# A change to a kernel

A Trainium2 kernel in raw Bass. Each change is traced through the code before it is run; then its result is given, and at the end why.

## The inputs

The reference program's inputs, by name, type and shape:

~~~text
x: float32 [3125, 128]
src: int32 [103125]
dst: int32 [103125]
edge_attr_32: float32 [103125, 32]
edge_weight: float32 [103125]
L0_gnn_W: float32 [32, 128]
L0_gnn_b: float32 [32]
L0_gnn_att_src: float32 [4, 32]
L0_gnn_att_dst: float32 [4, 32]
L2_gnn_w_in: float32 [128, 64]
L2_gnn_b_in: float32 [64]
L2_gnn_w_f1: float32 [32, 64]
L2_gnn_b_f1: float32 [64]
L2_gnn_w_f2: float32 [64, 64]
L2_gnn_b_f2: float32 [64]
L2_gnn_w_o1: float32 [64, 128]
L2_gnn_b_o1: float32 [128]
L2_gnn_w_o2: float32 [128, 128]
L2_gnn_b_o2: float32 [128]
L3_gnn_WQ: float32 [128, 128]
L3_gnn_bQ: float32 [128]
L3_gnn_WK: float32 [128, 128]
L3_gnn_bK: float32 [128]
L3_gnn_WV: float32 [128, 128]
L3_gnn_bV: float32 [128]
L3_gnn_WO: float32 [128, 128]
L3_gnn_bO: float32 [128]
L3_gnn_W1: float32 [128, 128]
L3_gnn_b1: float32 [128]
L3_gnn_W2: float32 [128, 128]
L3_gnn_b2: float32 [128]
L3_gnn_ln1_g: float32 [128]
L3_gnn_ln1_b: float32 [128]
L3_gnn_ln2_g: float32 [128]
L3_gnn_ln2_b: float32 [128]
~~~

## The kernel

This version passes the check below. Parts that the changes do not touch are left out, as marked.

~~~python
from contextlib import ExitStack
import math
import concourse.bass as bass
from concourse import mybir
F32 = mybir.dt.float32
BF16 = mybir.dt.bfloat16
F16 = mybir.dt.float16
I16 = mybir.dt.int16
I32 = mybir.dt.int32
U32 = mybir.dt.uint32
ALU = mybir.AluOpType
ACT = mybir.ActivationFunctionType
# ... lines 13 to 17 left out
P = 128
N = 3125
D = 128
# ... lines 21 to 23 left out
NP = NCH * CH
# ... lines 25 to 28 left out
TILES = -(-E // P)
LASTE = E - (TILES - 1) * P
G = 13
BODY = 2 * G
ITERS = TILES // BODY
IB = -(-TILES // P)
H0 = 4
O0 = 32
R = 32
F2 = 64
NH = 8
HD = D // NH
SUB = 4
SUBS = [(k, min(SUB, G - k)) for k in range(0, G, SUB)]
NSUB = len(SUBS)
BODY_SUBS = [(b, s, k0, kn) for b in range(2) for s, (k0, kn) in enumerate(SUBS)]
# ... lines 45 to 51 left out
WIN = 64
BPSUM = 512
FAR = 10000.0
CREDIT = BODY
# ... lines 56 to 77 left out
def build(nc, t, out):
    ctx = ExitStack()
    with ctx:
        def sb(name, shape, dt):
            return ctx.enter_context(nc.sbuf_tensor(name, shape, dt))
        def sem(name):
            return ctx.enter_context(nc.semaphore(name))
        tab_a = nc.dram_tensor("tab_a", (NP, 2 * H0), F32).ap()
        tab_w = nc.dram_tensor("tab_w", (NP, O0 + H0), F32).ap()
        tab_h = nc.dram_tensor("tab_h", (NP, D), F32).ap()
        tab_2 = nc.dram_tensor("tab_2", (NP, F2), F32).ap()
        tab_q = nc.dram_tensor("tab_q", (NP, D), F32).ap()
# ... lines 90 to 93 left out
        small = ctx.enter_context(nc.psum_tensor("small", [P, 512], F32))
# ... lines 95 to 98 left out
        va = sb("va", [P, NP], F32)
# ... lines 100 to 102 left out
        EC = IB * P
# ... lines 104 to 111 left out
        ga = sb("ga", [P, 2, G, 2 * D], F32)
        gb = sb("gb", [P, 2, G, D], F32)
        msg = sb("msg", [P, G * D], F32)
# ... lines 115 to 125 left out
        key_a = sb("key_a", [P, EC], BF16)
        key_b = sb("key_b", [P, EC], BF16)
        win_off = sb("win_off", [1, 2 * TILES], I16)
        covered = sb("covered", [1, 1], I32)
        iota_w = sb("iota_w", [P, WIN], BF16)
        wtmp = ga[:, 0, 0, 0:8 * IB].rearrange("p (j b) -> p j b", b=IB)
        NG = 2 * ITERS
# ... lines 133 to 145 left out
        attrT, hid, hid_r, hid_e = ([v[0:rows_, n * SUB * P:(n + 1) * SUB * P] for v in (va, vb)]
                                    for n, rows_ in enumerate((R, F2, F2, F2)))
        mrows = cnt[:, 0:2 * G * ROWM].rearrange("p (a k f) -> p a k f", a=2, f=ROWM)
        before = cnt[:, 2 * G * ROWM:2 * G * ROWM + P]
# ... lines 150 to 159 left out
        srows = ga[:, :, :, :].rearrange("p a k f -> p a (k f)")[:, :, 0:G * ROWM].rearrange("p a (k f) -> p a k f", f=ROWM)
# ... lines 161 to 165 left out
        def onehot_wins(b):
            return oh_flat[:, b * G * 2 * WIN:(b + 1) * G * 2 * WIN].rearrange("p (k w n) -> p k w n", w=2, n=WIN)
        def onehot_win(b, w):
            return onehot_wins(b)[:, :, w, :]
        def onehot_blks(b, w):
            return oh_flat[:, (b * 2 + w) * G * NB:(b * 2 + w + 1) * G * NB].rearrange("p (k n) -> p k n", n=NB)
        def onehot_grp(slot):
            return oh_flat[:, slot * G * P:(slot + 1) * G * P].rearrange("p (k n) -> p k n", n=P)
        ohT = va[:, 0:G * P]
        ohT_m = [hT[:, n * SUB * P:(n + 1) * SUB * P] for n in range(4)]
# ... lines 176 to 181 stand in the diff
            return acc[:, 6, :].bitcast(BF16)[:, n * SUB * P:(n + 1) * SUB * P]
        iota_i = vb[:, :].bitcast(I32)
        iota_h = sb("iota_h", [P, NP], F16)
        ident = sb("ident", [P, P], F32)
        avg = sb("avg", [P, P], F32)
# ... lines 187 to 202 left out
        w_in = sb("w_in", [D, F2], F32)
        w_f1 = sb("w_f1", [R, F2], F32)
        w_f2 = sb("w_f2", [F2, F2], F32)
        w_o1 = sb("w_o1", [2 * F2, D], F32)
# ... lines 207 to 209 left out
        rows = sb("rows", [1, O0 + 2 * F2 + 3 * D], F32)
        ROW = {}
        at = 0
        for name, width in (("L0_gnn_b", O0), ("L2_gnn_b_in", F2), ("L2_gnn_b_f2", F2),
                            ("L3_gnn_bQ", D), ("L3_gnn_bK", D), ("L3_gnn_bV", D)):
            ROW[name] = rows[0:1, at:at + width]
            at += width
# ... lines 217 to 230 left out
        const_v = sem("const_v")
        cov_ready = sem("cov_ready")
        win_step = sem("win_step")
        win_dma = sem("win_dma")
        z_part = sem("z_part")
# ... lines 236 to 241 stand in the diff
        flt_T = sem("flt_T")
        flt_Tc = sem("flt_Tc")
        flt_h = sem("flt_h")
        flt_abs = sem("flt_abs")
        flt_exp = sem("flt_exp")
# ... lines 247 to 259 left out
        def e4h_at(tile):
            return heads(ed[:, bass.ds(tile * H0, G * H0)])
        def exp_group(b):
            return parts[:, b, 0, 0:G * 3 * H0].rearrange("p (k h) -> p k h", k=G)
        def msg_wide(b):
            return msg[:, :].rearrange("p (k f) -> p k f", f=D)
        def msg_narrow(b):
            return srows[:, b, :, 0:F2]
        def res_of(m):
            f = m.shape[2]
            return res[:, 0:G * f].rearrange("p (k f) -> p k f", f=f)
        def parts_wide(b):
            return [parts[:, b, s, :].rearrange("p (k f) -> p k f", f=D) for s in range(3)]
        def parts_narrow(b):
            both = parts[:, b, 0, :].rearrange("p (k f) -> p k f", f=D)
            return [both[:, :, 0:F2], both[:, :, F2:D], parts[:, b, 1, 0:G * F2].rearrange("p (k f) -> p k f", f=F2)]
        class Pass:
            def __init__(self, q, gathers=True, parts=True, local=False, scores=0, scatters=True, loads=False):
                if scatters:
                    self.oh_ready = sem(f"oh_ready_{q}")
                    self.oh_used = sem(f"oh_used_{q}")
# ... lines 281 to 286 left out
                if parts:
                    self.msg = sem(f"msg_{q}")
                    self.part1 = sem(f"part1_{q}")
                    self.rest1 = sem(f"rest1_{q}")
                    self.part2 = sem(f"part2_{q}")
                if scores:
                    self.score = [sem(f"score{n}_{q}") for n in range(scores)]
                    self.weight = sem(f"weight_{q}")
                if local:
                    self.rows_in = [sem(f"rows_in0_{q}"), sem(f"rows_in1_{q}")]
                    self.rows_used = sem(f"rows_used_{q}")
                    self.turned = sem(f"turned_{q}")
                    self.turned_sb = sem(f"turned_sb_{q}")
# ... lines 300 to 302 left out
        pA = Pass("A", parts=False, local=True)
# ... lines 304 to 306 left out
        pM = Pass("M", parts=False, scatters=False, local=True)
        pE = Pass("E", gathers=False, loads=True)
        pF = Pass("F", scores=4, local=True)
        GRP_A, GRP_M, GRP_F = 0, NG, 2 * NG
# ... lines 311 to 320 left out
        loads = [(tabs[:, 0:FULL, :], xv[0:FULL * NB, :].rearrange("(b p) f -> p b f", p=NB)),
# ... lines 322 to 325 left out
                 (w_o1[0:F2, :], t["L2_gnn_w_o1"]), (w_o1[F2:2 * F2, :], t["L2_gnn_w_o1"]),
                 (w_o2[:, :], t["L2_gnn_w_o2"])]
        loads += [(wsq[:, n, :], t["L3_gnn_" + name]) for n, name in enumerate(SQ)]
# ... lines 329 to 333 left out
        def _(sp):
# ... lines 335 to 338 left out
            last = TILES - 1 - whole
            for name, staged, after, pads in (("dst", stage_i, None, 2), ("src", stage_i, "dst_f", 3),
# ... lines 341 to 347 left out
                sp.dma_start(staged[0:last, IB - 1, :], v[whole * P:(whole + last) * P].rearrange("(r e) -> r e", e=P))\
                    .then_inc(idx_loaded, 16)
                sp.dma_start(staged[last:last + 1, IB - 1, 0:LASTE],
                             v[(whole + last) * P:E].rearrange("(r e) -> r e", r=1)).then_inc(idx_loaded, 16)
# ... lines 352 to 355 left out
            def store(table, width, stage, c0=0):
                sp.wait_ge(node_step, AT[stage])
                sp.dma_start(dram_tab(table)[:, :, c0:c0 + width], tabs[:, :, 0:width]).then_inc(tab_done, 16)
            def window_bases(i):
                _, bases = nc.values_load_multi_w_load_instructions(
# ... lines 361 to 380 stand in the diff
            begin(sp, "filters")
            av = t["edge_attr_32"]
            def attributes(b, first, edges):
                if b == 0:
                    sp.dma_start(gb[:, b, :, 0:R], av[bass.ds(first, G * P), :].rearrange("(k e) f -> e k f", e=P))\
                        .then_inc(attr_in[b], 16)
                else:
                    sp.dma_start(gb[:, b, 0:G - 1, 0:R],
                                 av[bass.ds(first, (G - 1) * P), :].rearrange("(k e) f -> e k f", e=P))\
                        .then_inc(attr_in[b], 16)
                    sp.dma_start(gb[0:edges, b, G - 1, 0:R], av[bass.ds(first + (G - 1) * P, edges), :])\
                        .then_inc(attr_in[b], 16)
# ... lines 393 to 399 stand in the diff
                    rows(0, b, bases)
                with sp.Fori(1, ITERS - 1) as i:
                    bases = window_bases(i) if local else None
                    for b in range(2):
                        sp.wait_ge(attr_used, i * 2 + (b - 1))
                        attributes(b, i * (BODY * P) + b * GE, P)
                        rows(i, b, bases)
                bases = window_bases(ITERS - 1) if local else None
                for b in range(2):
                    sp.wait_ge(attr_used, (ITERS - 1) * 2 + b - 1)
                    attributes(b, (ITERS - 1) * BODY * P + b * GE, LASTE)
                    rows(ITERS - 1, b, bases)
# ... lines 412 to 419 left out
            with sp.Fori(0, ITERS) as i:
                for b in range(2):
                    sp.wait_ge(pE.taken, i * 2 + (b + 1))
                    sp.dma_start(srows[:, b, :, :].rearrange("p k f -> p (k f)"),
                                 tab_m[bass.ds(i * (BODY * P) + b * GE, GE), :].rearrange("(p k) f -> p (k f)", k=G))\
                        .then_inc(pE.gathered[b], 16)
            store(tab_q, D, f"tq_cp{LASTQ}")
            store(tab_kv, D, f"tk_cp{LASTQ}", 0)
# ... lines 428 to 434 stand in the diff
            sp.dma_start(out[FULL * NB:N, :], tabs[0:REST, FULL, :]).then_inc(out_done, 16)
            sp.wait_ge(out_done, 32)
        @block.gpsimd
        def _(pool):
# ... lines 439 to 456 left out
            def gather(q, tables):
                pool.sem_inc(q.taken, 2)
                with pool.Fori(0, ITERS) as i:
                    for b in range(2):
                        pool.wait_ge(q.taken, i * 2 + (b + 1))
                        pool.nop(nofuse=True)
                        for table, idx, staged, buf, width in tables:
                            nc.gpsimd.tensor_copy(staged[:, b, :], idx[:, bass.ds(i * BODY + b * G, G)])\
# ... lines 465 to 467 left out
                        for k in range(G):
                            for table, idx, staged, buf, width in tables:
                                nc.gpsimd.indirect_dma_start(
                                    buf[:, b, k, 0:width], None, table[:, :],
# ... lines 472 to 496 left out
            def fetch(i, b, staged):
                pool.wait_ge(pM.taken, i * 2 + (b + 1))
                pool.nop(nofuse=True)
                nc.gpsimd.tensor_copy(idx_a[:, b, :], dst_idx[:, bass.ds(i * BODY + b * G, G)])\
                    .then_inc(pM.idx_staged, 1)
                pool.wait_ge(pM.idx_staged, staged)
                pool.nop(nofuse=True)
                for k in range(G):
                    nc.gpsimd.indirect_dma_start(
                        ga[:, b, k, 0:F2], None, tab_2[:, :],
                        bass.IndirectOffsetOnAxis(ap=idx_a[:, b, k:k + 1].bitcast(U32), axis=0))\
                        .then_inc(pM.gathered[b], 16)
            def send(i, b, staged):
                pool.wait_ge(rows_made, i * 2 + (b + 1))
                pool.nop(nofuse=True)
                nc.gpsimd.tensor_copy(place_g[:, b, :], place_i[:, bass.ds(i * BODY + b * G, G)])\
                    .then_inc(pM.idx_staged, 1)
                pool.wait_ge(pM.idx_staged, staged)
# ... lines 515 to 520 left out
            pool.sem_inc(pM.taken, 2)
# ... lines 522 to 536 left out
            pool.sem_inc(pE.taken, 2)
# ... lines 538 to 545 left out
        def _(act):
# ... lines 547 to 552 left out
            def table(n, width, done):
# ... lines 554 to 559 left out
            def turn_copy(q, i, b, s):
                k0, k1 = (0, WB) if s == 0 else (WB, G)
                act.wait_ge(q.turned, i * 4 + (b * 2 + s + 1))
                act.wait_ge(q.rows_used, i * 2 + (b + 2))
                nc.scalar.activation(ohT[:, k0 * P:k1 * P], small_bf()[:, 0:(k1 - k0) * P], ACT.Copy)\
                    .then_inc(q.turned_sb, 1)
            def split(q, i, b, source, widths):
                g1 = i * 2 + (b + 1)
                first, second = widths(b)[0:2]
                act.wait_ge(q.msg, g1)
                act.wait_ge(q.oh_used, i * BODY + (b * G + CREDIT - G))
                nc.scalar.activation(first, source(b), ACT.Copy).then_inc(q.part1, 1)
                act.wait_ge(q.rest1, g1)
                nc.scalar.activation(second, res_of(source(b)), ACT.Copy).then_inc(q.part2, 1)
# ... lines 574 to 589 left out
            with act.Fori(0, ITERS) as i:
                for b in range(2):
                    act.wait_ge(pB.oh_used, i * BODY + (b * G + CREDIT - G))
                    act.nop(nofuse=True)
                    nc.scalar.activation(exp_group(b), exp_parts[:, bass.ds(i * BODY + b * G, G), :], ACT.Copy)\
                        .then_inc(pB.part3, 1)
            stage("den_cp", nodes(va[0:3 * H0, :]), acc[0:3 * H0, :, 0:CH], ACT.Copy)
            begin(act, "passC")
            with act.Fori(0, ITERS) as i:
                for b in range(2):
                    split(pC, i, b, msg_wide, parts_wide)
            layernorm("ln1")
            table("th", D, 2)
            begin(act, "passD")
            with act.Fori(0, ITERS) as i:
                for b in range(2):
                    act.wait_ge(pD.gathered[b], pD.have_rows(i))
                    act.wait_ge(pD.oh_used, i * BODY + (b * G + CREDIT - G))
                    nc.scalar.activation(parts_wide(b)[0], ga[:, b, :, 0:D], ACT.Copy).then_inc(pD.part1, 1)
                    act.wait_ge(pD.rest1, i * 2 + (b + 1))
                    nc.scalar.activation(parts_wide(b)[1], res_of(msg_wide(b)), ACT.Copy).then_inc(pD.part2, 1)
            layernorm("ln2")
            table("t2", F2, 3)
            begin(act, "filters")
            def attr_copy(i, n, local):
                k = sub_at(i, n)[1][3]
                act.wait_ge(flt_T, i * len(BODY_SUBS) + (n + 1))
                if local:
                    nc.scalar.activation(ohT_m[n % 4][:, 0:k * P], turned_m(n % 2)[:, 0:k * P], ACT.Copy)
                nc.scalar.activation(attrT[n % 2][:, 0:k * P], acc[0:R, n % 2, 0:k * P], ACT.Copy).then_inc(flt_Tc, 1)
            def filters(i, last, local):
                for n, (b, s, k0, k) in enumerate(BODY_SUBS):
                    n1 = i * len(BODY_SUBS) + (n + 1)
                    relu, e = hid_r[n % 2][:, 0:k * P], hid_e[n % 2][:, 0:k * P]
                    act.wait_ge(flt_h, n1)
# ... lines 625 to 636 stand in the diff
                with act.Fori(0, ITERS - 1) as i:
                    filters(i, False, local)
                filters(ITERS - 1, True, local)
            with act.If(act.value_load(covered[0:1, 0:1], min_val=0, max_val=1)):
                all_filters(True)
# ... lines 642 to 644 left out
            with act.Fori(0, ITERS) as i:
                for b in range(2):
                    act.wait_ge(pE.gathered[b], (i + 1) * 16)
                    act.wait_ge(pE.oh_used, i * BODY + (b * G + CREDIT - G))
                    nc.scalar.activation(parts_narrow(b)[0], msg_narrow(b), ACT.Copy).then_inc(pE.part1, 1)
                    act.wait_ge(pE.rest1, i * 2 + (b + 1))
                    nc.scalar.activation(parts_narrow(b)[1], res_of(msg_narrow(b)), ACT.Copy).then_inc(pE.part2, 1)
            stage("agg_cp", nodes(va[:, :]), acc[:, :, 0:CH], ACT.Copy)
            b_o1 = col("L2_gnn_b_o1")
            stage("o1_relu", nodes(va[:, :]), acc[:, :, 0:CH], ACT.Relu, bias=b_o1)
            stage("o1_abs", nodes(vb[:, :]), acc[:, :, 0:CH], ACT.Abs, bias=b_o1)
            stage("o1_exp", vb[:, :], vb[:, :], ACT.Exp, scale=-1.0)
            stage("o1_ln", vb[:, :], vb[:, :], ACT.Ln, bias=1.0)
            layernorm("ln3")
            table("tq", D, 4)
# ... lines 660 to 676 stand in the diff
            with act.Else():
                with act.Fori(0, ITERS) as i:
                    edges_F(i, False, False)
            layernorm("ln4")
            stage("w1_relu", nodes(va[:, :]), acc[:, :, 0:CH], ACT.Relu, bias=col("L3_gnn_b1"))
            layernorm("ln5")
            table("fin", D, 7)
        @block.vector
# ... lines 685 to 695 stand in the diff
            def onehots(q, i, b, key):
                for k in range(G):
                    onehot_tile(q, i, b * G + k, key)
            def onehot_tile(q, i, n, key):
                dve.wait_ge(q.oh_used, i * BODY + (n - 1 + CREDIT))
                nc.vector.tensor_scalar(onehot[:, n % 2, :], iota_h[:, :], key[:, bass.ds(i * BODY + n, 1)], None,
                                        ALU.is_equal).then_inc(q.oh_ready, 1)
            def both_ways(run):
                dve.wait_ge(cov_ready, 1)
                with dve.If(dve.value_load(covered[0:1, 0:1], min_val=0, max_val=1)):
# ... lines 706 to 718 stand in the diff
                begin(dve, f"{n}_recip")
                step(nc.vector.reciprocal(vb[:, :], vb[:, :]))
                begin(dve, f"{n}_out")
                if relu:
                    step(nc.vector.scalar_tensor_tensor(out=hT[:, :], in0=va[:, :], scalar=0.0, in1=vb[:, :],
                                                        op0=ALU.max, op1=ALU.mult))
                else:
                    step(nc.vector.tensor_tensor(hT[:, :], va[:, :], vb[:, :], ALU.mult))
            def windows():
# ... lines 728 to 732 left out
                first, last, ca, cb, lim, base_a, base_b, off = (wtmp[:, j, :] for j in range(8))
                ka, kb = (v[:, 0:EC].rearrange("p (b e) -> p b e", e=P) for v in (va, vb))
                def each(x):
                    return x.unsqueeze(2).broadcast_to([P, IB, P])
# ... lines 737 to 739 left out
                link(nc.vector.tensor_reduce(first, ka, AXX, ALU.min))
                link(nc.vector.tensor_reduce(last, stage_f[:, :, :], AXX, ALU.max))
                for node, chunk in ((first, ca), (last, cb)):
# ... lines 743 to 746 left out
                link(nc.vector.tensor_scalar(lim, ca, float(CH), float(CH - WIN), ALU.mult, ALU.add))
                link(nc.vector.tensor_tensor(base_a, first, lim, ALU.min))
                link(nc.vector.tensor_scalar(lim, cb, float(CH), None, ALU.mult))
                link(nc.vector.scalar_tensor_tensor(out=base_b, in0=last, scalar=1.0 - WIN, in1=lim,
                                                    op0=ALU.add, op1=ALU.max))
                for w, (chunk, base) in enumerate(((ca, base_a), (cb, base_b))):
                    link(nc.vector.scalar_tensor_tensor(out=off, in0=chunk, scalar=float(BPSUM - CH), in1=base,
# ... lines 754 to 766 left out
            def groups():
# ... lines 768 to 790 left out
                dve.sem_inc(node_step, 1)
            def onehots_grp(before, i, b, slot):
                g1 = i * 2 + (b + 1 + before)
                nc.vector.tensor_scalar(grp_key[:, :], dst_key[:, bass.ds(i * BODY + b * G, G)],
                                        grp_base[:, bass.ds(i * 2 + b, 1)], None, ALU.subtract).then_inc(grp_keyed, 1)
                dve.wait_ge(grp_keyed, g1)
                nc.vector.tensor_tensor(onehot_grp(slot), iota_h[:, 0:P].unsqueeze(1).broadcast_to([P, G, P]),
                                        grp_key[:, :].unsqueeze(2).broadcast_to([P, G, P]), ALU.is_equal)\
                    .then_inc(grp_hot, 1)
                dve.wait_ge(grp_hot, g1)
# ... lines 801 to 843 left out
            def edges_A():
                with dve.Fori(0, ITERS) as i:
                    for b in range(2):
                        onehots_grp(GRP_A, i, b, 2)
                        onehots_win(pA, i, b)
                        dve.wait_ge(pA.gathered[b], pA.have_rows(i))
                        dve.wait_ge(pA.local, i * 2 + (b + 1))
                        dve.nop(nofuse=True)
                        nc.vector.tensor_tensor(e4h_at(i * BODY + b * G), ga[:, b, :, 0:H0], heads(small[:, 0:G * H0]),
                                                ALU.add).then_inc(pA.taken, 1)
            def edges_A_all():
                with dve.Fori(0, ITERS) as i:
                    for b in range(2):
                        dve.wait_ge(pA.gathered[b], pA.have_rows(i, 2))
                        dve.nop(nofuse=True)
                        nc.vector.tensor_tensor(e4h_at(i * BODY + b * G), ga[:, b, :, 0:H0], gb[:, b, :, H0:2 * H0],
                                                ALU.add).then_inc(pA.taken, 1)
# ... lines 861 to 888 left out
            def edges_C(targets):
                with dve.Fori(0, ITERS) as i:
                    for b in range(2):
                        g1 = i * 2 + (b + 1)
                        dve.wait_ge(pC.gathered[b], pC.have_rows(i))
                        dve.nop(nofuse=True)
                        nc.vector.tensor_tensor(alpha[:, :].rearrange("p (k h) -> p k h", h=H0), e4h_at(i * BODY + b * G),
                                                ga[:, b, :, O0:O0 + H0], ALU.mult).then_inc(pC.weight, 1)
                        dve.wait_ge(pC.weight, g1)
                        dve.nop(nofuse=True)
                        nc.vector.tensor_tensor(
# ... lines 900 to 902 left out
                            ALU.mult).then_inc(pC.msg, 1)
                        dve.wait_ge(pC.msg, g1)
                        dve.sem_inc(pC.taken, 1)
# ... lines 906 to 912 left out
            def edges_D(targets):
                with dve.Fori(0, ITERS) as i:
                    for b in range(2):
                        g1 = i * 2 + (b + 1)
                        first, second, third = parts_wide(b)
                        dve.wait_ge(pD.part1, g1)
                        nc.vector.tensor_tensor(res_of(msg_wide(b)), ga[:, b, :, 0:D], first, ALU.subtract)\
                            .then_inc(pD.rest1, 1)
                        dve.wait_ge(pD.part2, g1)
                        dve.sem_inc(pD.taken, 1)
                        nc.vector.tensor_tensor(third, res_of(msg_wide(b)), second, ALU.subtract).then_inc(pD.part3, 1)
                        dve.wait_ge(pD.part3, g1)
# ... lines 925 to 989 left out
            def messages(i, first, last, local):
                for b in range(2):
# ... lines 992 to 995 left out
                    for s, (k0, kn) in enumerate(SUBS):
                        n1 = i * (2 * NSUB) + (b * NSUB + s + 1)
                        if local and s == 1 and not (last and b == 1):
                            onehots_grp(GRP_M, i + b, 1 - b, 1 - b)
                        dve.wait_ge(flt_ln, n1)
                        nc.vector.scalar_tensor_tensor(
                            out=hid[s % 2][:, 0:kn * P], in0=hid_r[s % 2][:, 0:kn * P], scalar=-LOG2,
                            in1=hid_e[s % 2][:, 0:kn * P], op0=ALU.add, op1=ALU.add).then_inc(flt_hid, 1)
                        if s == 0 and not local:
                            dve.wait_ge(pM.gathered[b], pM.have_rows(i))
                        dve.wait_ge(flt_W, n1)
                        dve.nop(nofuse=True)
                        if local:
                            def by_tile(x):
                                return x.rearrange("p (k f) -> p k f", f=F2)
                            rows = mrows[:, b, k0:k0 + kn, 0:F2]
# ... lines 1012 to 1015 left out
                            dve.wait_ge(flt_weighted, n1)
# ... lines 1017 to 1026 left out
                    dve.wait_ge(flt_m, i * (2 * NSUB) + (b + 1) * NSUB)
                    dve.sem_inc(rows_made, 1)
                    dve.sem_inc(pM.taken, 1)
# ... lines 1030 to 1041 left out
            dve.sem_inc(node_step, 1)
            begin(dve, "passE")
            def parts_E(i, b):
                g1 = i * 2 + (b + 1)
                first, second, third = parts_narrow(b)
                dve.wait_ge(pE.part1, g1)
                nc.vector.tensor_tensor(res_of(msg_narrow(b)), msg_narrow(b), first, ALU.subtract)\
                    .then_inc(pE.rest1, 1)
                dve.wait_ge(pE.part2, g1)
                nc.vector.tensor_tensor(third, res_of(msg_narrow(b)), second, ALU.subtract).then_inc(pE.part3, 1)
                dve.wait_ge(pE.part3, g1)
            def edges_E():
                with dve.Fori(0, ITERS) as i:
                    for b in range(2):
                        dve.wait_ge(pE.gathered[b], (i + 1) * 16)
                        for w, base in enumerate((base_sa, base_sb)):
                            ins = nc.vector.tensor_scalar(key_s[:, w, :], srows[:, b, :, F2],
                                                          base[:, bass.ds(i * 2 + b, 1)], None, ALU.subtract)
                        ins.then_inc(keys_made, 1)
                        dve.wait_ge(keys_made, i * 2 + (b + 1))
                        dve.wait_ge(pE.oh_used, i * BODY + (b * G + CREDIT - G))
                        for w in range(2):
                            ins = nc.vector.tensor_tensor(
                                onehot_blks(b, w), iota_h[:, 0:NB].unsqueeze(1).broadcast_to([P, G, NB]),
                                key_s[:, w, :].unsqueeze(2).broadcast_to([P, G, NB]), ALU.is_equal)
                        ins.then_inc(pE.oh_ready, 1)
                        parts_E(i, b)
                        dve.sem_inc(pE.taken, 1)
            def edges_E_all():
                with dve.Fori(0, ITERS) as i:
                    for b in range(2):
                        dve.wait_ge(pE.gathered[b], (i + 1) * 16)
                        parts_E(i, b)
                        for k in range(G):
                            n = b * G + k
                            dve.wait_ge(pE.oh_used, i * BODY + (n - 1 + CREDIT))
                            ins = nc.vector.tensor_scalar(onehot[:, n % 2, :], iota_h[:, :], srows[:, b, k, F2:F2 + 1],
                                                          None, ALU.is_equal).then_inc(pE.oh_ready, 1)
                        dve.wait_ge(pE.oh_ready, i * BODY + (b + 1) * G)
                        dve.sem_inc(pE.taken, 1)
# ... lines 1082 to 1086 left out
            step(nc.vector.scalar_tensor_tensor(out=va[:, :], in0=va[:, :], scalar=-LOG2, in1=vb[:, :],
                                                op0=ALU.add, op1=ALU.add))
            begin(dve, "x3")
            step(nc.vector.scalar_tensor_tensor(out=nodes(xT[:, :]), in0=acc[:, :, 0:CH], scalar=col("L2_gnn_b_o2"),
                                                in1=nodes(xT[:, :]), op0=ALU.add, op1=ALU.add))
            layernorm("ln3", xT[:, :], True)
# ... lines 1093 to 1116 stand in the diff
                    dve.wait_ge(pF.score[1], g1)
                    nc.vector.tensor_scalar(sc[:, :, :], sc[:, :, :], 1.0 / math.sqrt(HD), 5.0, ALU.mult, ALU.min)\
# ... lines 1119 to 1126 stand in the diff
                        ga[:, b, :, D:2 * D].rearrange("p k (h o) -> p k h o", o=HD),
                        ex[:, :, :].unsqueeze(3).broadcast_to([P, G, NH, HD]), ALU.mult).then_inc(pF.msg, 1)
                    nc.vector.scalar_tensor_tensor(
# ... lines 1130 to 1140 stand in the diff
                onehots_grp(GRP_F, 0, 0, 2)
                with dve.Fori(0, ITERS - 1) as i:
                    edges_F(i, False, True)
                edges_F(ITERS - 1, True, True)
            with dve.Else():
# ... lines 1146 to 1157 left out
            step(nc.vector.tensor_scalar(nodes(va[:, :]), acc[:, :, 0:CH], colred[:, 3:4], None, ALU.mult))
# ... lines 1159 to 1162 left out
            begin(dve, "g1")
# ... lines 1164 to 1173 left out
        def _(pe):
            mm = nc.tensor.matmul
# ... lines 1176 to 1184 left out
            def table(n, x, w, bias=None):
# ... lines 1186 to 1204 left out
            def scatter_tile(q, stationaries, i, b, k):
                n = b * G + k
                pe.wait_ge(q.oh_ready, i * BODY + (n + 1))
# ... lines 1208 to 1211 left out
                ins.then_inc(q.oh_used, 1)
# ... lines 1213 to 1219 left out
            def window_offsets(i, b):
                _, offs = nc.values_load_multi_w_load_instructions(
# ... lines 1222 to 1225 left out
            def scatter_windows(q, stationaries, i, b, offs):
                for k in range(G):
                    for st in stationaries(b, k):
                        for w in range(2):
                            ins = mm(acc_row[0:st.shape[1], bass.ds(offs[2 * k + w], WIN)], st,
                                     onehot_win(b, w)[:, k, :], start=False, stop=False)
                ins.then_inc(q.oh_used, G)
            def in_windows(q, stationaries):
                with pe.Fori(0, ITERS) as i:
                    for b in range(2):
                        offs = window_offsets(i, b)
                        pe.wait_ge(q.part3, i * 2 + (b + 1))
                        pe.wait_ge(q.oh_ready, i * 2 + (b + 1))
                        scatter_windows(q, stationaries, i, b, offs)
            def turn(q, before, i, b):
                pe.wait_ge(grp_hot, i * 2 + (b + 1 + before))
                for s, (k0, k1) in enumerate(((0, WB), (WB, G))):
                    if s == 1:
                        pe.wait_ge(q.turned_sb, i * 4 + (b * 2 + 1))
                    for k in range(k0, k1):
                        ins = nc.tensor.transpose(small_bf()[:, (k - k0) * P:(k - k0 + 1) * P],
                                                  onehot_grp(2)[:, k, :], ident_bf[:, :])
                    ins.then_inc(q.turned, 1)
            def counting(b, k):
                return [ones_bf[:, :]]
            def windows_A():
                pe.sem_inc(pA.rows_used, 2)
                with pe.Fori(0, ITERS) as i:
                    for b in range(2):
                        offs = window_offsets(i, b)
                        pe.wait_ge(pA.taken, i * 2 + (b + 2))
                        turn(pA, GRP_A, i, b)
                        pe.wait_ge(pA.turned_sb, i * 4 + (b * 2 + 2))
                        pe.wait_ge(pA.rows_in[b], (i + 1) * 16)
                        for k in range(G):
                            ins = mm(small[:, k * H0:(k + 1) * H0], ohT[:, k * P:(k + 1) * P],
                                     win_rows(b, 0, H0), start=True, stop=True)
                        ins.then_inc(pA.local, 1)
                        pe.wait_ge(pA.local, i * 2 + (b + 1))
                        pe.sem_inc(pA.rows_used, 1)
                        pe.wait_ge(pA.oh_ready, i * 2 + (b + 1))
# ... lines 1267 to 1294 stand in the diff
            def scatter(name, stationaries, rows_out, q, q_all, windows):
                begin(pe, name)
                open_acc(rows_out)
                if windows:
                    pe.wait_ge(cov_ready, 1)
                    pe.wait_ge(win_dma, 32)
                    with pe.If(pe.value_load(covered[0:1, 0:1], min_val=0, max_val=1)):
                        pe.sem_inc(q.oh_used, CREDIT)
                        windows()
                    with pe.Else():
                        pe.sem_inc(q_all.oh_used, CREDIT)
                        all_nodes(q_all, stationaries)
                else:
                    pe.sem_inc(q_all.oh_used, CREDIT)
# ... lines 1309 to 1312 left out
            def narrow(b, k):
                return [parts[:, b, 0, k * D:(k + 1) * D], parts[:, b, 1, k * F2:(k + 1) * F2]]
# ... lines 1315 to 1320 left out
            for name, staged in (("dst_T", stage_f), ("ka_T", va), ("kb_T", vb), ("src_T", stage_f), ("w_T", stage_f)):
# ... lines 1322 to 1328 left out
            nc.tensor.transpose(small[0:O0, 0:2 * H0], att[:, :], ident[0:2 * H0, 0:2 * H0])
            nc.tensor.transpose(small[:, 64:64 + O0], w0[:, :], ident[0:O0, 0:O0]).then_inc(node_step, 1)
# ... lines 1331 to 1349 left out
            mm(small[:, P:P + NBLK], avg[:, :], counts, start=True, stop=True).then_inc(node_step, 1)
# ... lines 1351 to 1363 left out
            def attr_hidden(i, n):
                n1 = i * len(BODY_SUBS) + (n + 1)
                i, (b, s, k0, kn) = sub_at(i, n)
                pe.wait_ge(flt_Tc, n1)
                if s == NSUB - 1:
                    pe.sem_inc(attr_used, 1)
                mm(acc[0:F2, 2 + n % 2, 0:kn * P], w_f1[:, :], attrT[n % 2][:, 0:kn * P], start=True, stop=True)\
                    .then_inc(flt_h, 1)
            def attr_filter(i, n, local):
                b, s, k0, kn = BODY_SUBS[n]
                pe.wait_ge(flt_hid, i * len(BODY_SUBS) + (n + 1))
                if local:
                    if s == 0:
                        pe.wait_ge(pM.rows_in[b], (i + 1) * 16)
# ... lines 1378 to 1381 left out
                    if s == NSUB - 1:
                        ins.then_inc(pM.rows_used, 1)
# ... lines 1384 to 1403 left out
            pe.sem_inc(pM.rows_used, 2)
# ... lines 1405 to 1410 left out
            pe.sem_inc(pE.oh_used, CREDIT)
            with pe.If(pe.value_load(covered_s[0:1, 0:1], min_val=0, max_val=1)):
                with pe.Fori(0, ITERS) as i:
                    _, offs = nc.values_load_multi_w_load_instructions(
                        blk_offs[0:1, bass.ds(i * 4, 4)], engines=[PE_ENGINE], min_val=0, max_val=NCH * BPSUM - NB,
                        skip_runtime_bounds_check_because="blocks of nodes by their number")
                    for b in range(2):
                        pe.wait_ge(pE.oh_ready, i * 2 + (b + 1))
# ... lines 1419 to 1424 left out
                        ins.then_inc(pE.oh_used, G)
# ... lines 1426 to 1460 left out
~~~

## The check

Each version is built for the chip and then run in the instruction-level simulator with its race detector on. The run must end, and the outputs must be finite and agree with the reference within bounds. A version can fail by a data race, a semaphore race, a deadlock, NaN or inf, wrong values, a read of memory that it has not written, or a refusal by the build. The simulator fills memory that was never written with NaN and refuses most reads of bytes that still belong to an earlier tile. The race detector takes semaphore waits and drains, with what follows from them, as order. Queue order serves between TensorE's matmuls and transposes, except in the row-tile case below; on another engine it does not order a compute instruction's write after an earlier compute instruction's read, whatever the distance. It also counts as data races, when nothing orders them, two engines on one PSUM bank and 32-partition quadrant, reads included; two matmuls from different row tiles of one tiling mode into one bank and quadrant; and two Pool instructions in which different Q7 cores both read or both write the same 16 partitions, the cores being counted from each operand's start partition. A wait on an engine's compute instruction covers its earlier compute instructions. Most reads of SBUF or PSUM bytes last written under another tensor's name are refused, padding included.

## Change 1, to the kernel above

~~~diff
--- before.py
+++ after.py
@@ -176,6 +176,13 @@
         WB = G // 2 + 1
         def win_rows(b, c0, width):
             return gb[:, b, 0, c0:c0 + width]
+        def win_rows_q(b):
+            return va[:, G * P + b * D:G * P + (b + 1) * D]
+        LB = 2
+        BODY_LOCALS = [(b, k, min(LB, G - k)) for b in range(2) for k in range(0, G, LB)]
+        NLB = len(BODY_LOCALS) // 2
+        def local_q(n, k):
+            return small[:, n % 2 * LB * D:(n % 2 * LB + k) * D]
         def small_bf():
             return small[:, :].bitcast(BF16)
         def turned_m(n):
@@ -236,6 +243,7 @@
         z_ready = sem("z_ready")
         grp_step = sem("grp_step")
         grp_keyed = sem("grp_keyed")
+        local_sb = sem("local_sb")
         grp_hot = sem("grp_hot")
         attr_in = [sem("attr_in0"), sem("attr_in1")]
         attr_used = sem("attr_used")
@@ -361,20 +369,20 @@
                     grp_row[0:1, bass.ds(i * 2, 2)], engines=[SP_ENGINE], min_val=0, max_val=NP - P,
                     skip_runtime_bounds_check_because="groups() keeps the windows among the nodes")
                 return bases
-            def window_load(q, i, b, bases, table, c0, width, into):
+            def window_load(q, i, b, bases, table, c0, width, rows):
                 sp.wait_ge(q.rows_used, i * 2 + (b + 1))
-                sp.dma_start(win_rows(b, into, width), table[bass.ds(bases[b], P), c0:c0 + width])\
+                sp.dma_start(rows, table[bass.ds(bases[b], P), c0:c0 + width])\
                     .then_inc(q.rows_in[b], 16)
-            def window_rows(q, table, c0, width):
+            def window_rows(q, table, c0, width, rows):
                 with sp.Fori(0, ITERS) as i:
                     bases = window_bases(i)
                     for b in range(2):
-                        window_load(q, i, b, bases, table, c0, width, 0)
+                        window_load(q, i, b, bases, table, c0, width, rows(b))
             store(tab_a, 2 * H0, f"ta_cp{LASTQ}")
             sp.wait_ge(cov_ready, 1)
             sp.wait_ge(tab_done, 16)
             with sp.If(sp.value_load(covered[0:1, 0:1], min_val=0, max_val=1)):
-                window_rows(pA, tab_a, H0, H0)
+                window_rows(pA, tab_a, H0, H0, lambda b: win_rows(b, 0, H0))
             store(tab_w, O0 + H0, "den_recip")
             store(tab_h, D, f"th_cp{LASTQ}")
             store(tab_2, F2, f"t2_cp{LASTQ}")
@@ -393,7 +401,7 @@
             def all_attributes(local):
                 def rows(i, b, bases):
                     if local:
-                        window_load(pM, i, b, bases, tab_2, 0, F2, F2)
+                        window_load(pM, i, b, bases, tab_2, 0, F2, win_rows(b, F2, F2))
                 bases = window_bases(0) if local else None
                 for b in range(2):
                     attributes(b, b * GE, P)
@@ -428,7 +436,7 @@
             store(tab_kv, D, f"tv_cp{LASTQ}", D)
             sp.wait_ge(tab_done, 16 * 7)
             with sp.If(sp.value_load(covered[0:1, 0:1], min_val=0, max_val=1)):
-                window_rows(pF, tab_q, 0, D)
+                window_rows(pF, tab_q, 0, D, win_rows_q)
             sp.wait_ge(node_step, AT[f"fin_cp{LASTQ}"])
             sp.dma_start(out[0:FULL * NB, :].rearrange("(b p) f -> p b f", p=NB), tabs[:, 0:FULL, :])\
                 .then_inc(out_done, 16)
@@ -625,12 +633,12 @@
                     hidden = acc[0:F2, 2 + n % 2, 0:k * P]
                     nc.scalar.activation(e, hidden, ACT.Abs, bias=col("L2_gnn_b_f1")).then_inc(flt_abs, 1)
                     nc.scalar.activation(relu, hidden, ACT.Relu, bias=col("L2_gnn_b_f1"))
-                    if not last or n + 2 < len(BODY_SUBS):
-                        attr_copy(i, n + 2, local)
                     act.wait_ge(flt_abs, n1)
                     nc.scalar.activation(e, e, ACT.Exp, scale=-1.0).then_inc(flt_exp, 1)
                     act.wait_ge(flt_exp, n1)
                     nc.scalar.activation(e, e, ACT.Ln, bias=1.0).then_inc(flt_ln, 1)
+                    if not last or n + 2 < len(BODY_SUBS):
+                        attr_copy(i, n + 2, local)
             def all_filters(local):
                 attr_copy(0, 0, local)
                 attr_copy(0, 1, local)
@@ -660,17 +668,33 @@
             table("tk", D, 5)
             table("tv", D, 6)
             begin(act, "passF")
+            def local_copies(i, b):
+                for n, (b_, k0, k) in enumerate(BODY_LOCALS):
+                    if b_ == b:
+                        act.wait_ge(pF.local, i * len(BODY_LOCALS) + (n + 1))
+                        nc.scalar.activation(gb[:, b, k0:k0 + k, :], local_q(n, k).rearrange("p (k f) -> p k f", f=D),
+                                             ACT.Copy).then_inc(local_sb, 1)
             def edges_F(i, last, local):
                 for b in range(2):
-                    if local and not (last and b == 1):
-                        for s in range(2):
-                            turn_copy(pF, i + b, 1 - b, s)
-                    act.wait_ge(pF.score[3], i * 2 + (b + 1))
+                    g1 = i * 2 + (b + 1)
+                    ahead = (i + b, 1 - b) if local and not (last and b == 1) else None
+                    act.wait_ge(pF.score[3], g1)
                     nc.scalar.activation(ex[:, :, :], sc[:, :, :], ACT.Exp).then_inc(pF.weight, 1)
-                    split(pF, i, b, msg_wide, parts_wide)
+                    first, second, _ = parts_wide(b)
+                    act.wait_ge(pF.msg, g1)
+                    act.wait_ge(pF.oh_used, i * BODY + (b * G + CREDIT - G))
+                    nc.scalar.activation(first, msg_wide(b), ACT.Copy).then_inc(pF.part1, 1)
+                    if ahead:
+                        turn_copy(pF, *ahead, 0)
+                    act.wait_ge(pF.rest1, g1)
+                    nc.scalar.activation(second, res_of(msg_wide(b)), ACT.Copy).then_inc(pF.part2, 1)
+                    if ahead:
+                        turn_copy(pF, *ahead, 1)
+                        local_copies(*ahead)
             with act.If(act.value_load(covered[0:1, 0:1], min_val=0, max_val=1)):
                 for s in range(2):
                     turn_copy(pF, 0, 0, s)
+                local_copies(0, 0)
                 with act.Fori(0, ITERS - 1) as i:
                     edges_F(i, False, True)
                 edges_F(ITERS - 1, True, True)
@@ -685,11 +709,13 @@
         def _(dve):
             def step(ins):
                 ins.then_inc(node_step, 1)
-            def split(q, i, b, source, widths, credit=0):
+            def split(q, i, b, source, widths, between=None):
                 g1 = i * 2 + (b + 1)
                 first, second, third = widths(b)
                 dve.wait_ge(q.part1, g1)
                 nc.vector.tensor_tensor(res_of(source(b)), source(b), first, ALU.subtract).then_inc(q.rest1, 1)
+                if between:
+                    between()
                 dve.wait_ge(q.part2, g1)
                 nc.vector.tensor_tensor(third, res_of(source(b)), second, ALU.subtract).then_inc(q.part3, 1)
                 dve.wait_ge(q.part3, g1)
@@ -706,13 +732,18 @@
                     run(onehots_win)
                 with dve.Else():
                     run(lambda q, i, b: onehots(q, i, b, dst_key))
+            def onehot_half(q, i, b, w):
+                key = (key_a, key_b)[w]
+                if w == 0:
+                    dve.wait_ge(q.oh_used, i * BODY + (b * G + CREDIT - G))
+                ins = nc.vector.tensor_tensor(
+                    onehot_win(b, w), iota_w[:, :].unsqueeze(1).broadcast_to([P, G, WIN]),
+                    key[:, bass.ds(i * BODY + b * G, G)].unsqueeze(2).broadcast_to([P, G, WIN]), ALU.is_equal)
+                if w == 1:
+                    ins.then_inc(q.oh_ready, 1)
             def onehots_win(q, i, b):
-                dve.wait_ge(q.oh_used, i * BODY + (b * G + CREDIT - G))
-                for w, key in enumerate((key_a, key_b)):
-                    ins = nc.vector.tensor_tensor(
-                        onehot_win(b, w), iota_w[:, :].unsqueeze(1).broadcast_to([P, G, WIN]),
-                        key[:, bass.ds(i * BODY + b * G, G)].unsqueeze(2).broadcast_to([P, G, WIN]), ALU.is_equal)
-                ins.then_inc(q.oh_ready, 1)
+                for w in range(2):
+                    onehot_half(q, i, b, w)
             def layernorm(n, x, relu):
                 begin(dve, f"{n}_center")
                 step(nc.vector.tensor_tensor(nodes(va[:, :]), nodes(x), acc[:, :, 0:CH], ALU.subtract))
@@ -1093,24 +1124,15 @@
             begin(dve, "passF")
             def products(i, b, local):
                 dve.wait_ge(pF.gathered[b], pF.have_rows(i, 1 if local else 2))
-                if not local:
-                    nc.vector.tensor_tensor(msg[:, :].rearrange("p (k f) -> p k f", f=D), gb[:, b, :, :],
-                                            ga[:, b, :, 0:D], ALU.mult).then_inc(pF.score[0], 1)
-                    dve.wait_ge(pF.score[0], i * 2 + (b + 1))
-                    return
-                for s, (k0, kn) in enumerate(SUBS):
-                    n1 = i * len(BODY_SUBS) + (b * NSUB + s + 1)
-                    dve.wait_ge(pF.local, n1)
-                    nc.vector.tensor_tensor(msg_wide(b)[:, k0:k0 + kn, :],
-                                            small[:, 0:kn * D].rearrange("p (k f) -> p k f", f=D),
-                                            ga[:, b, k0:k0 + kn, 0:D], ALU.mult).then_inc(pF.score[0], 1)
-                dve.wait_ge(pF.score[0], n1 + 1)
+                if local:
+                    dve.wait_ge(local_sb, i * len(BODY_LOCALS) + ((b + 1) * NLB + 2))
+                nc.vector.tensor_tensor(msg[:, :].rearrange("p (k f) -> p k f", f=D), gb[:, b, :, :],
+                                        ga[:, b, :, 0:D], ALU.mult).then_inc(pF.score[0], 1)
+                dve.wait_ge(pF.score[0], i * 2 + (b + 1))
             def edges_F(i, last, local):
                 for b in range(2):
                     g1 = i * 2 + (b + 1)
                     products(i, b, local)
-                    if local and not (last and b == 1):
-                        onehots_grp(GRP_F, i + b, 1 - b, 2)
                     nc.vector.tensor_reduce(sc[:, :, :].rearrange("p k h -> p (k h)"),
                                             msg[:, :].rearrange("p (k f) -> p k f", f=HD), AXX, ALU.add)\
                         .then_inc(pF.score[1], 1)
@@ -1119,8 +1141,8 @@
                         .then_inc(pF.score[2], 1)
                     dve.wait_ge(pF.score[2], g1)
                     nc.vector.tensor_scalar(sc[:, :, :], sc[:, :, :], -5.0, None, ALU.max).then_inc(pF.score[3], 1)
-                    if local:
-                        onehots_win(pF, i, b)
+                    if local and not (last and b == 1):
+                        onehots_grp(GRP_F, i + b, 1 - b, 2)
                     dve.wait_ge(pF.weight, g1)
                     nc.vector.tensor_tensor(
                         msg[:, :].rearrange("p (k h o) -> p k h o", h=NH, o=HD),
@@ -1130,11 +1152,13 @@
                         out=exv[:, :, :],
                         in0=dst_key[:, bass.ds(i * BODY + b * G, G)].unsqueeze(2).broadcast_to([P, G, NH]),
                         scalar=-HALF - 0.5, in1=ex[:, :, :], op0=ALU.is_gt, op1=ALU.mult).then_inc(z_part, 1)
+                    if local:
+                        onehot_half(pF, i, b, 0)
                     dve.wait_ge(z_part, g1)
                     nc.vector.tensor_tensor(zacc[:, :, :], zacc[:, :, :], exv[:, :, :], ALU.add).then_inc(z_ready, 1)
                     dve.wait_ge(pF.msg, g1)
                     dve.sem_inc(pF.taken, 1)
-                    split(pF, i, b, msg_wide, parts_wide)
+                    split(pF, i, b, msg_wide, parts_wide, (lambda: onehot_half(pF, i, b, 1)) if local else None)
                     if not local:
                         onehots(pF, i, b, dst_key)
             with dve.If(dve.value_load(covered[0:1, 0:1], min_val=0, max_val=1)):
@@ -1267,28 +1291,32 @@
                         scatter_windows(pA, counting, i, b, offs)
                 pe.wait_ge(pA.taken, ITERS * 2 + 2)
             def windows_F():
+                def q_of_dst(i, b):
+                    pe.wait_ge(local_sb, i * len(BODY_LOCALS) + (b * NLB + 2))
+                    turn(pF, GRP_F, i, b)
+                    pe.wait_ge(pF.turned_sb, i * 4 + (b * 2 + 2))
+                    pe.wait_ge(pF.rows_in[b], (i + 1) * 16)
+                    for n, (b_, k0, kn) in enumerate(BODY_LOCALS):
+                        if b_ != b:
+                            continue
+                        pe.wait_ge(local_sb, i * len(BODY_LOCALS) + (n + 1))
+                        for k in range(k0, k0 + kn):
+                            ins = mm(local_q(n, LB)[:, (k - k0) * D:(k - k0 + 1) * D], ohT[:, k * P:(k + 1) * P],
+                                     win_rows_q(b), start=True, stop=True)
+                        ins.then_inc(pF.local, 1)
+                    pe.wait_ge(pF.local, i * len(BODY_LOCALS) + (b + 1) * NLB)
+                    pe.sem_inc(pF.rows_used, 1)
                 def edges_F(i, last):
                     for b in range(2):
+                        if not (last and b == 1):
+                            q_of_dst(i + b, 1 - b)
                         offs = window_offsets(i, b)
-                        pe.wait_ge(pF.turned_sb, i * 4 + (b * 2 + 2))
-                        pe.wait_ge(pF.rows_in[b], (i + 1) * 16)
-                        for s, (k0, kn) in enumerate(SUBS):
-                            n1 = i * len(BODY_SUBS) + (b * NSUB + s + 1)
-                            pe.wait_ge(pF.score[0], n1)
-                            for j in range(kn):
-                                ins = mm(small[:, j * D:(j + 1) * D], ohT[:, (k0 + j) * P:(k0 + j + 1) * P],
-                                         win_rows(b, 0, D), start=True, stop=True)
-                            ins.then_inc(pF.local, 1)
-                        pe.wait_ge(pF.score[0], n1 + 1)
-                        pe.sem_inc(pF.rows_used, 1)
-                        if not (last and b == 1):
-                            turn(pF, GRP_F, i + b, 1 - b)
                         pe.wait_ge(pF.oh_ready, i * 2 + (b + 1))
                         pe.wait_ge(pF.part3, i * 2 + (b + 1))
                         scatter_windows(pF, wide, i, b, offs)
                 pe.sem_inc(pF.rows_used, 2)
-                pe.sem_inc(pF.score[0], 1)
-                turn(pF, GRP_F, 0, 0)
+                pe.sem_inc(local_sb, 2)
+                q_of_dst(0, 0)
                 with pe.Fori(0, ITERS - 1) as i:
                     edges_F(i, False)
                 edges_F(ITERS - 1, True)
~~~

### Trace

1. Hunks in order.
 - Names: `win_rows_q(b)` is `va` columns 1664+128b to 1792+128b. `LB = 2`, `BODY_LOCALS` and `NLB` are new, and `local_q(n, k)` is a half of PSUM tensor `small`.
 - Semaphore `local_sb` is new.
 - SP: `window_load` takes a destination AP. Pass F now loads into `va` instead of `gb`.
 - ACT filters: `attr_copy(i, n + 2, local)` moves after the Ln.
 - ACT pass F: `local_copies` moves `small` into `gb`, and `turn_copy` is spread around the two split copies.
 - DVE: `split` gets `between`, and `onehots_win` is cut into `onehot_half`.
 - DVE pass F: `products` becomes one whole multiply from `gb`, `onehots_grp` moves after `score[3]`, and the one-hot halves move.
 - PE: `q_of_dst` is new and runs one group ahead of the scatter.

2. Shapes. G=13 and LB=2 give blocks (0,2), (2,2) ... (10,2), (12,1), seven per buffer, so NLB=7 and `len(BODY_LOCALS)` is 14. `local_q(0,2)` is `small[:, 0:256]` and `local_q(1,2)` is `small[:, 256:512]`. The tensor is `nc.psum_tensor("small", [P, 512], F32)`, which is 2048 bytes per partition. The Trainium skill's PSUM page puts a bank at 2 KiB, so both halves lie in one bank and every access covers all four quadrants.

3. The SP change. Does the load into `va` overlap `ohT`? `ohT = va[:, 0:G * P]` ends at column 1664, and the rows take 1664 to 1920, inside NP, which is at least 3125. Earlier users of `va` are the ln3 stages. SP waits `tab_done` for 16*7, which includes the store after `tv_cp`, and it also waits `rows_used`, credited by PE inside `windows_F`. PE reads the rows after `pe.wait_ge(pF.rows_in[b], (i + 1) * 16)`, so the bytes are written first. Group g=2 needs `rows_used` 3, which comes after group 0 is finished. Pass A and pass M keep their old addresses. This place holds.

4. The filters change. Could moving `attr_copy` starve Ln or PE? The Abs, Relu, Exp and Ln depend only on `flt_h` and ACT's own semaphores, so `flt_ln` comes no later than before, and `flt_Tc` for n+2 follows. The `flt_Tc` increment still comes after the Relu that reads bank 2+n%2, so a PE wait on it still covers that read. `attrT[n % 2]` is rewritten after `flt_h` of n, which ends its reader. The PE driving loop is left out, but the moved wait does not put anything in front of an increment that needs it. Closed.

5. Waits for pass F, checked for a deadlock. PE starts with `pe.sem_inc(local_sb, 2)` and runs `q_of_dst(0, 0)`. The first wait is local_sb >= 2, met. `turn` needs `grp_hot` from `onehots_grp(GRP_F, 0, 0, 2)` on DVE, which is issued before the loop. The two ACT `turn_copy` calls need `rows_used` 2, credited. Then come seven blocks, and ACT brings `local_sb` to 9. DVE's `products` waits for (0+1)*7+2 = 9, met.
 In the first trip with b=0, PE does `q_of_dst(0, 1)`: local_sb >= 9, then `grp_hot` from DVE, issued after `score[3]`. ACT's order is exp, part1, `turn_copy` 0, part2, `turn_copy` 1, `local_copies(0, 1)`. DVE reaches rest1 after part1 without needing PE, so ACT progresses. Then PE scatters (0,0).
 At i=1, b=0, ACT's first split copy needs oh_used 39, which is CREDIT 26 plus 13. That scatter precedes. In the last iteration b=1 skips `ahead` on all three engines. No cycle appears.

6. `gb` and the one-hots. ACT writes `gb[:, 1-b]` after `score[3]` of the current group. DVE's earlier product from that buffer precedes it in DVE order and is covered by the wait. DVE rewrites slot 2 of `oh_flat` (from column 3328) after `products`, whose wait on `local_sb` implies that the transposes which read slot 2 are done. The window halves occupy columns 0 to 3328, so they do not meet slot 2. `onehot_half(..., 0)` waits `oh_used`, and half 1 signals `oh_ready`, a wait on which covers half 0. These close.

7. Matmul legality. `mm` into `local_q(n, LB)[:, ...]` writes 128 fp32 columns inside one bank, with `start=True`. That clears `has_written` bits over the bank but not data, as the PSUM page states, and nothing accumulates there. ACT reads fp32 from PSUM into SBUF, which is allowed. Values are not threatened by these.

8. PSUM sharing between PE and ACT inside `q_of_dst`. The question is whether PE can write one half of `small` while ACT reads the other. PE waits `pe.wait_ge(local_sb, i * len(BODY_LOCALS) + (n + 1))` with two credits already in.
 - n=0: needs 1, has 2. PE writes columns 0:256 and increments `pF.local` to 1.
 - n=1: needs 2, still has the credit of 2. PE writes columns 256:512 with no dependence on any ACT copy.
 - ACT, for n=0: `act.wait_ge(pF.local, i * len(BODY_LOCALS) + (n + 1))` needs 1, then reads `small[:, 0:256]`.
 So ACT's read of block 0 starts when block 0's matmuls end, exactly when block 1's matmuls may run. ACT waits only for `pF.local` 1, and PE waits for no copy, so neither access is ordered before the other.
 - n=2: needs 3, so copy 0 is done, but copy 1 may be running while PE writes 0:256. The pattern repeats to n=6, and in a middle trip: i=5, n=9 needs 80 = 2 + 78 copies, which are blocks up to 70+7, so copy 78 (n=8) is free to overlap.

9. Does disjointness of columns excuse it? The two halves are the same 2 KiB bank and the same 128 partitions. The PSUM page says the collision is by bank and quadrant, at any address, reads included, and the detector counts that as a data race. The removed code used one credit: `pe.sem_inc(pF.score[0], 1)` with `pe.wait_ge(pF.score[0], n1)`, so each block waited for all earlier readers. Two credits remove that order.

10. Other uses of `small` nearby. The transposes of the next group wait `local_sb` for b*7+2 plus the base, which means all earlier copies are done. `turn` half 1 waits `turned_sb`, and the blocks wait for the second `turn_copy`. Only the block pipeline is open.

11. Semaphore `local_sb` has increments from PE (2) and ACT. PE's increment precedes `pF.local`, on which ACT waits, so the increments are ordered.

12. Weighing. The only fault found is PE writing block n of `small` beside ACT reading block n-1 in the same bank, from the first group of pass F on the covered path. No wait closes it on any schedule. No deadlock, wrong address or unwritten read precedes it. The forecast is a data race report, a PSUM bank conflict between TensorE and ScalarE.

Verdict before the run: it fails with a data race (chance of passing: 4 in 100).

### Result

The version failed with a data race.

~~~text
PsumBankConflict: PSUM bank conflict (core 0): Activation READ(small) and the earlier PE WRITE(small) both use PSUM bank 7, partitions 0-31, and nothing orders them: the earlier instruction is PE instruction #26642 and engine Activation is only synchronized with PE instructions through #26640.
Prior Instruction I-11804 :  PE Matmult out=[dt.float32@small_set+384:[[512, 128], [1, 128]]] in=[dt.float32@va_set+1664:[[3136, 128], [1, 128]], dt.float32@va_set+384:[[3136, 128], [1, 128]]] start_tensor_calc=True stop_tensor_calc=True tile_size=(128, 128) tile_position=(0, 0)  update:S[local_F]++1
Current Instruction I-2558 : ACT Activation wait:S[local_F]>=1 out=[dt.float32@gb_set:[[3328, 128], [1, 256]]] in=[dt.float32@small_set:[[512, 128], [1, 256]], 0, 1, 0] func=ActivationFunctionType.Copy  update:S[local_sb]++1
~~~

## Trying a fix

Steps 8 and 9 found it. PE I-11804 is in block 1 (`va_set+384`, `small_set+384`, bank 7); ACT I-2558 is copy 0, waiting only for `local_F` 1. `acc` uses chunk index 6, so likely no bank is spare; a repair can order each block after all earlier copies: one credit.

~~~diff
--- before.py
+++ after.py
@@ -1126,5 +1126,5 @@
                 dve.wait_ge(pF.gathered[b], pF.have_rows(i, 1 if local else 2))
                 if local:
-                    dve.wait_ge(local_sb, i * len(BODY_LOCALS) + ((b + 1) * NLB + 2))
+                    dve.wait_ge(local_sb, i * len(BODY_LOCALS) + ((b + 1) * NLB + 1))
                 nc.vector.tensor_tensor(msg[:, :].rearrange("p (k f) -> p k f", f=D), gb[:, b, :, :],
                                         ga[:, b, :, 0:D], ALU.mult).then_inc(pF.score[0], 1)
@@ -1293,5 +1293,5 @@
             def windows_F():
                 def q_of_dst(i, b):
-                    pe.wait_ge(local_sb, i * len(BODY_LOCALS) + (b * NLB + 2))
+                    pe.wait_ge(local_sb, i * len(BODY_LOCALS) + (b * NLB + 1))
                     turn(pF, GRP_F, i, b)
                     pe.wait_ge(pF.turned_sb, i * 4 + (b * 2 + 2))
@@ -1316,5 +1316,5 @@
                         scatter_windows(pF, wide, i, b, offs)
                 pe.sem_inc(pF.rows_used, 2)
-                pe.sem_inc(local_sb, 2)
+                pe.sem_inc(local_sb, 1)
                 q_of_dst(0, 0)
                 with pe.Fori(0, ITERS - 1) as i:
~~~

With one credit, the unchanged block wait n+1 requires n copies, so block 1 waits for copy 0 and no read in bank 7 stays open. The group wait and the wait in `products` drop by one and still mean all copies. The new dependence is a chain between PE and ACT without a cycle, since ACT waits only for the block just finished. The remaining risk is a later fault hidden in the moved one-hots or left-out lines. Chance of passing: 88 in 100.

The patched version passed the check.

The pass bears out the cause and the counts; nothing was run on a chip. The patch cures the fault: a block's matmuls now wait for all earlier copies. It gives up the overlap of TensorE on one half of `small` with ACT on the other, so the halves in `local_q` no longer serve that purpose. That no bank is spare was a guess at the left-out allocation of `acc`. No run tested the other hunks alone.

## Why change 1 failed

The rule that decides the case is that PSUM is guarded by bank and quadrant, not by address; the Trainium skill's PSUM page and the check both state it. Before the change, the single credit on `pF.score[0]` made each block wait for the DVE products that read the earlier ones.

The fault is real on trn2 whenever the two accesses overlap in time: the skill page measured wrong reads and status 1004 for TensorE writes against ScalarE reads on one bank and quadrant, disjoint columns included. This kernel was not run on a chip.

The trace in hindsight. The forecast before the run was right. Steps 8 and 9 decided it.

Step 4 rests on the left-out PE driver loop, as it says. The patched version's run reported no fault at the places closed in steps 3 to 6 and 10.

To carry over. When a PSUM buffer is split in two so that TensorE can fill one part while another engine empties the other, check that the parts lie in different banks or quadrants; a credit of two within one bank and quadrant removes the needed order.
